# A change to a kernel

A Trainium2 kernel in raw Bass. Each change is traced through the code before it is run; then its result is given, and at the end why.

## The inputs

From the reference program:

~~~python
kernel_name = 'mk_prb_d1_jaxref_r8_a4b6ab'
~~~

The reference program's inputs, by name, type and shape:

~~~text
L0_attn_hidden_states: float32 [4, 256, 256]
L0_attn_w_qkv: float32 [256, 8192]
L0_attn_w_z: float32 [256, 4096]
L0_attn_w_b: float32 [256, 32]
L0_attn_w_a: float32 [256, 32]
L0_attn_w_out: float32 [4096, 256]
L0_attn_conv_w: float32 [8192, 4]
L0_attn_dt_bias: float32 [32]
L0_attn_A_log: float32 [32]
L0_attn_norm_weight: float32 [128]
L0_ffn_router_w: float32 [256, 8]
L0_ffn_w1: float32 [8, 256, 1024]
L0_ffn_w2: float32 [8, 512, 256]
L0_ffn_w_gate: float32 [256, 1024]
L0_ffn_w_up: float32 [256, 1024]
L0_ffn_w_down: float32 [1024, 256]
~~~

## The kernel

This version passes the check below. Parts that the changes do not touch are left out, as marked.

~~~python
from contextlib import ExitStack
import concourse.bass as bass
from concourse import mybir
F32 = mybir.dt.float32
F32R = mybir.dt.float32r
I32 = mybir.dt.int32
U32 = mybir.dt.uint32
ALU = mybir.AluOpType
ACT = mybir.ActivationFunctionType
P = 128
B, S, D = 4, 256, 256
T = B * S
NT = T // P
KD = D // P
# ... lines 15 to 21 left out
NBLK = 2 + 2 * REP
# ... lines 23 to 35 left out
def build(nc, x, w_heads, w_out, w_b, w_a, dt_bias, A_log, norm_w, router_w, w_up, w_down, out):
# ... lines 37 to 40 left out
    with ExitStack() as ctx:
        def sb(name, shape, dt=F32, where=ctx):
            return where.enter_context(nc.sbuf_tensor(name, shape, dt))
        def sem(name, where=ctx):
            return where.enter_context(nc.semaphore(name))
        acc = sb("acc", [P, NT, D])
        xhi = sb("xhi", [P, KD, T], F32R)
        xlo = sb("xlo", [P, KD, T], F32R)
# ... lines 49 to 57 left out
        wraw = sb("wraw", [P, KD * NBLK * P + (2 + REP) * KS])
        whi = [sb("whi0", [P, KD, NBLK * P], F32R)]
        wlo = [sb("wlo0", [P, KD, NBLK * P], F32R)]
        taps = [sb("taps0", [P, 2 + REP, KS])]
        with ExitStack() as shared_only:
            w1hi = sb("w1hi", [P, KD, 2 * F], F32R, shared_only)
            w1lo = sb("w1lo", [P, KD, 2 * F], F32R, shared_only)
        kq = sb("kq", [P, B, 2, S])
        sqk = sb("sqk", [P, B, 2, S])
# ... lines 67 to 76 left out
        pj_full = sem("proj_full")
# ... lines 78 to 80 left out
        sq_made = sem("kq_squares_made")
        turned = sem("key_sums_turned")
        small = sem("key_scales")
        cross_made = sem("cross_decay_made")
        decay_made = sem("decay_made")
        v_full = sem("rv_full")
        v_free = sem("rv_emptied")
        ys_out = [sem(f"block_out_written{i}") for i in range(2)]
        head_w_in = sem("head_weights_in")
        head_w_hi = sem("head_hi_made")
        head_w_lo = sem("head_lo_made")
        NB = 2 * T // P + E - 1
        xs_dram = nc.dram_tensor("xs_scratch", (NB * P, D), F32).ap()
        ys_dram = nc.dram_tensor("ys_scratch", (NB * P, D), F32).ap()
        with ExitStack() as c2:
            w1a = sb("w1a", [P, E, KD, 2 * F], F32, c2)
            w2a = sb("w2a", [P, E, FJ, D], F32, c2)
            sg = [sb(f"sg{i}", [P, 512], F32, c2) for i in range(2)]
            xn = sb("xn", [P, NT, D], F32, c2)
            soft = sb("soft", [P, 4, S], F32, c2)
            ratio = sb("ratio", [P, S], F32, c2)
            egx = sb("egx", [P, EC], F32, c2)
            wrb = sb("wrb", [P, KD, E + HV], F32, c2)
            wa = sb("wa", [P, KD, HV], F32, c2)
            dtb = sb("dtb", [P, 1], F32, c2)
            alog = sb("alog", [P, 1], F32, c2)
            nega = sb("nega", [P, 1], F32, c2)
            nw = sb("nw", [P, 1], F32, c2)
# ... lines 109 to 113 left out
            iota_i = sb("iota_i", [P, NB], I32, c2)
            iota_f = sb("iota_f", [P, NB], F32, c2)
# ... lines 116 to 125 left out
            upto = sb("upto", [P, E, NT], F32, c2)
            over = sb("over", [P, E, E], F32, c2)
            nblk = sb("nblk", [P, E], F32, c2)
            blkend = sb("blkend", [P, E], F32, c2)
            place = sb("place", [P, NT, E], F32, c2)
            posf = sb("posf", [P, 2 * NT], F32, c2)
            past = sb("past", [P, NB, E], F32, c2)
            bexpf = sb("bexpf", [P, NB], F32, c2)
            bexp = sb("bexp", [P, NB], I32, c2)
            xT = hid[:, 0:KD, :]
            xsT = [sb(f"xsT{i}", [P, KD, P], F32, c2) for i in range(2)]
            hb = [soft[:, 2 * i:2 * i + 2, :].rearrange("p a s -> p (a s)") for i in range(2)]
            hbT = [w2s[:, 0, 2 * i:2 * i + 2, :].rearrange("p a d -> p (a d)") for i in range(2)]
            yb = [hid[:, 0, i * D:(i + 1) * D] for i in range(2)]
            pg = [c2.enter_context(nc.psum_tensor(f"pg{i}", [P, 512], F32)) for i in range(2)]
            pu = [c2.enter_context(nc.psum_tensor(f"pu{i}", [P, 512], F32)) for i in range(2)]
            pd = [c2.enter_context(nc.psum_tensor(f"pd{i}", [P, 512], F32)) for i in range(2)]
            pf = pd[1][:].rearrange("p (b s) -> p b s", b=2)
            px = [c2.enter_context(nc.psum_tensor(f"px{i}", [P, 512], F32)) for i in range(2)]
            pT = [bank[:] for bank in pg + pu]
# ... lines 146 to 152 stand in the diff
            expert_in = sem("expert_weights_in", c2)
            dve = sem("setup_dve_done", c2)
            act = sem("setup_act_done", c2)
            pool = sem("setup_pool_done", c2)
            pe = sem("setup_pe_done", c2)
            acc_in = sem("acc_made", c2)
            route = sem("routing_step", c2)
            counted = sem("slots_counted", c2)
            decay = sem("decay_step", c2)
            decay_act = sem("decay_act_step", c2)
            eg_out = sem("decays_out", c2)
# ... lines 164 to 167 left out
            silu_done = sem("silu_done", c2)
            h_made = sem("hidden_made", c2)
# ... lines 170 to 178 left out
            y_made = sem("block_out_made", c2)
            DVE_XN, ACT_STD = 2 * NT + 4, 1
            ACT_XT, ACT_XHI = ACT_STD + 4, ACT_STD + 8
            N_LO = DVE_XN + 4
            SHARED = [(s, j, half) for s in range(ES) for half in range(2) for j in range(FJ)]
            NS = len(SHARED)
            ROUTED = 16 + 2 * NT
            N_ABS, N_SP = 2, 17
            FIRST, SCANS = (14, 15, 16, 17), (7, 8, 9, 10)
            def first_piece(q):
                return q % 2, q // 2
# ... lines 190 to 196 stand in the diff
                        if s == 0:
                            sp.dma_start(wrb[:, :, 0:E], router_w.rearrange("(k p) e -> p k e", p=P)).then_inc(small_in, 16)
                            sp.dma_start(wrb[:, :, E:], w_b.rearrange("(k p) e -> p k e", p=P)).then_inc(small_in, 16)
                            sp.dma_start(wa[:], w_a.rearrange("(k p) e -> p k e", p=P)).then_inc(small_in, 16)
                            for b in range(B):
                                rows = slice(b * HV, (b + 1) * HV)
                                sp.dma_start(dtb[rows], dt_bias.rearrange("(h o) -> h o", o=1)).then_inc(small_in, 16)
                                sp.dma_start(alog[rows], A_log.rearrange("(h o) -> h o", o=1)).then_inc(small_in, 16)
                            sp.dma_start(nw[:], norm_w.rearrange("(h o) -> h o", o=1)).then_inc(small_in, 16)
                    for e in range(E - ES):
                        sp.dma_start(w1a[:, e], w_up[e]).then_inc(expert_in, 16)
                        sp.dma_start(w2a[:, e], w_down[e]).then_inc(expert_in, 16)
                        if e == 1:
                            sp.wait_ge(pool, 6)
                            for h in range(D // P):
                                sp.dma_start(xs_dram.rearrange("(j p) d -> p j d", p=P)[:, :, h * P:(h + 1) * P],
                                             start[:, S:EC].unsqueeze(1).to_broadcast([P, NB, P])).then_inc(blank, 16)
# ... lines 214 to 221 left out
                    for j in range(NT):
                        sp.dma_start(xn[:, j % NT, :], xs_dram[j * P:(j + 1) * P]).then_inc(xs_in[j % NT], 16)
# ... lines 224 to 232 left out
                    for j in range(NB):
                        if j + NT < NB:
                            sp.wait_ge(xt_full, j + 1)
                            sp.dma_start(xn[:, j % NT, :], xs_dram[(j + NT) * P:(j + NT + 1) * P]).then_inc(xs_in[j % NT], 16)
# ... lines 237 to 239 left out
                    for j in range(NB - 4, NB):
# ... lines 241 to 243 left out
                def _(gp):
                    gp.memset(start[:], 0.0).then_inc(pool, 1)
                    gp.memset(ones[:], 1.0).then_inc(pool, 1)
                    gp.memset(every[:], 1.0).then_inc(pool, 1)
                    gp.iota(iota_i[:], pattern=[[1, NB]], base=0, channel_multiplier=0).then_inc(pool, 1)
                    gp.wait_ge(pool, 1)
                    for tile in (start[:, 0:P], start[:, P:S]):
                        gp.affine_select(out=tile, in_=tile, compare_op=ALU.not_equal, fill=1.0, base=0,
                                         pattern=[[-1, P]], channel_multiplier=1).then_inc(pool, 1)
                    gp.wait_ge(pool, 3)
                    gp.affine_select(out=earlier[:], in_=every[:], compare_op=ALU.is_gt, fill=0.0, base=0,
                                     pattern=[[1, P]], channel_multiplier=-1).then_inc(pool, 1)
                    gp.memset(full[:], 1.0).then_inc(pool, 1)
# ... lines 257 to 263 stand in the diff
                        if s:
                            gp.wait_ge(u_full, s * NS // ES)
                        if s == 0:
                            gp.wait_ge(dve, DVE_XN)
                        gp.tensor_tensor(w1lo[:], w1a[:, E - ES + s], w1hi[:].bitcast(F32), ALU.subtract).then_inc(w_lo, 1)
                    split(0)
                    gp.wait_ge(blank, 16 * (D // P))
                    gp.wait_ge(route, ROUTED)
                    for i in range(2 * NT):
                        gp.indirect_dma_start(out=xs_dram, out_offset=bass.IndirectOffsetOnAxis(ap=posi[:, i:i + 1], axis=0),
                                              in_=xn[:, i % NT, :], in_offset=None).then_inc(scattered, 16)
                    split(1)
                    gp.wait_ge(head_w_in, 16)
                    gp.tensor_copy(taps[0][:], wraw[:, KD * NBLK * P:].rearrange("p (c k) -> p c k", k=KS)).then_inc(head_w_lo, 1)
                    gp.wait_ge(head_w_hi, 1)
                    gp.tensor_tensor(wlo[0][:], wraw[:, 0:KD * NBLK * P].rearrange("p (k f) -> p k f", k=KD),
                                     whi[0][:].bitcast(F32), ALU.subtract).then_inc(head_w_lo, 1)
                @block.scalar
                def _(a):
                    def hi(s):
                        a.wait_ge(shared_in[s], 32)
                        if s:
                            a.wait_ge(u_full, s * NS // ES)
# ... lines 287 to 293 left out
                    for n in range(4):
                        a.copy(xhi[:, n // 2, (n % 2) * 512:(n % 2 + 1) * 512], pT[n]).then_inc(act, 1)
# ... lines 296 to 299 left out
                    for n, (s, j, half) in enumerate(SHARED):
                        if n == NS // ES:
                            hi(1)
                        a.wait_ge(g_full, n + 1)
                        if n > 1:
                            a.wait_ge(h_made, n - 1)
                        a.activation(sg[n % 2][:], pg[n % 2][:], ACT.Silu).then_inc(silu_done, 1)
# ... lines 307 to 315 left out
                        elif n == 10:
                            a.wait_ge(decay, N_SP)
                            a.activation(egx[:, P:EC], soft[:, 3, :], ACT.Exp, scale=nega[:]).then_inc(decay_act, 1)
                            a.activation(egx[:, 0:P], soft[:, 3, P:S], ACT.Exp, scale=nega[:]).then_inc(decay_act, 1)
                    a.wait_ge(head_w_in, 16)
                    a.copy(whi[0][:], wraw[:, 0:KD * NBLK * P].rearrange("p (k f) -> p k f", k=KD)).then_inc(head_w_hi, 1)
# ... lines 322 to 326 left out
                    def first_tap(q):
                        a.wait_ge(pj_full, q + 1)
# ... lines 329 to 333 left out
                    def first_silu(q):
                        a.wait_ge(conv_step, 3 * (q + 1))
                        blk, half = first_piece(q)
                        a.activation(kq[:, 2 * half:2 * half + 2, 1 - blk, :], conv[q % 2], ACT.Silu).then_inc(silu_made, 1)
                    for j in range(NB):
                        a.wait_ge(g_full, NS + j + 1)
                        a.wait_ge(h_made, NS + j - 1)
                        a.activation(sg[j % 2][:], pg[j % 2][:], ACT.Silu).then_inc(silu_done, 1)
# ... lines 342 to 351 left out
                        if j in SCANS:
                            i = SCANS.index(j)
                            a.wait_ge(decay_made, 2 * i + 2)
                            for r in range(REP):
                                a.activation(eg[:, r, i, S:EC], eg[:, r, i, S:EC], ACT.Copy,
                                             scale=eg[:, r, i, S - 1:S]).then_inc(cross_made, 1)
                    turned_hidden(NB - 1)
                @block.vector
                def _(v):
# ... lines 361 to 380 left out
                    def locate():
# ... lines 382 to 391 left out
                        v.tensor_tensor(past[:], iota_f[:].unsqueeze(2).to_broadcast([P, NB, E]),
                                        blkend[:].unsqueeze(1).to_broadcast([P, NB, E]), ALU.is_ge)
# ... lines 394 to 411 left out
                    def softplus(part):
# ... lines 413 to 432 left out
                            assert done[0] == N_SP, done
                        else:
                            v.wait_ge(decay_act, 4)
                            v.memset(egx[:, P:P + 1], 0.0).then_inc(decay, 1)
                            v.tensor_tensor_scan(egx[:, S:EC], egx[:, S:EC], start[:, S:EC], 1.0, ALU.mult, ALU.add).then_inc(decay, 1)
                    def add(n):
                        v.wait_ge(d_full, n + 1)
                        if n == 0:
                            v.wait_ge(acc_in, 1)
                        if n >= NT // 2:
                            v.wait_ge(d_added, n - NT // 2 + 1)
# ... lines 444 to 451 stand in the diff
                        v.bn_aggr(mv[:, t, :], st[:, t, :]).then_inc(dve, 1)
                    v.wait_ge(dve, 2 * NT)
                    v.tensor_scalar(rstd[:], mv[:, :, 1], EPS_LN, None, ALU.add).then_inc(dve, 1)
                    v.wait_ge(act, ACT_STD)
                    v.reciprocal(rstd[:], rstd[:]).then_inc(dve, 1)
                    v.wait_ge(dve, 2 * NT + 2)
                    v.wait_ge(acc_in, 1)
# ... lines 459 to 465 stand in the diff
                        v.wait_ge(act, ACT_XT + n + 1)
                        v.tensor_tensor(xlo[:, n // 2, (n % 2) * 512:(n % 2 + 1) * 512], pT[n],
                                        xhi[:, n // 2, (n % 2) * 512:(n % 2 + 1) * 512].bitcast(F32),
                                        ALU.subtract).then_inc(dve, 1)
                    v.wait_ge(pe, 5)
                    v.wait_ge(small_in, 12 * 16)
                    choose()
                    v.tensor_scalar(nwneg[:], nw[:], -1.0, None, ALU.mult).then_inc(dve, 1)
                    for n, (s, j, half) in enumerate(SHARED):
                        v.wait_ge(u_full, n + 1)
                        v.wait_ge(silu_done, n + 1)
                        if half == 0 and j == 0 and s:
                            v.wait_ge(d_full, 2)
                        if half == 1 and j == 0 and s:
                            v.wait_ge(d_full, 4)
                        v.tensor_tensor(hid[:, j, half * 512:(half + 1) * 512], pu[n % 2][:], sg[n % 2][:], ALU.mult).then_inc(h_made, 1)
# ... lines 482 to 491 left out
                    def turned_rows(j):
                        v.wait_ge(xt_full, j + 1)
                        if j > 1:
                            v.wait_ge(u_full, NS + j - 1)
                        v.tensor_copy(xsT[j % 2][:], px[0][:, 0:D].rearrange("p (k t) -> p k t", k=KD)).then_inc(xt_made, 1)
# ... lines 497 to 501 left out
                    def first_conv(q):
                        v.wait_ge(tap_made, q + 1)
                        for s in range(1, KS):
                            if s > 1:
                                v.wait_ge(conv_step, 3 * q + s - 1)
                            y = conv[q % 2][:, :, s:S]
                            v.scalar_tensor_tensor(out=y, in0=pf[:, :, 0:S - s],
                                                   scalar=taps[0][:, first_piece(q)[0], KS - 1 - s:KS - s], in1=y,
                                                   op0=ALU.mult, op1=ALU.add).then_inc(conv_step, 1)
                    def scan(i):
                        v.wait_ge(eg_in, 16)
                        for r in range(REP):
                            decay_row = eg[:, r, i, 0:S]
                            v.tensor_tensor_scan(decay_row, decay_row, start[:, 0:S], 0.0, ALU.mult, ALU.add).then_inc(decay_made, 1)
                    def first_scales():
# ... lines 517 to 521 left out
                        v.tensor_scalar(sqe[0][:].rearrange("p (b c) -> p b c", c=2), sums[:, :, 0, :], EPS_L2, EPS_RMS * P,
                                        ALU.add, ALU.mult).then_inc(v_free, 1)
# ... lines 524 to 534 left out
                    for j in range(NB):
                        v.wait_ge(u_full, NS + j + 1)
                        v.wait_ge(silu_done, NS + j + 1)
                        if j > 1:
                            v.wait_ge(ht_full, j - 1)
                        v.tensor_tensor(hb[j % 2], pu[j % 2][:], sg[j % 2][:], ALU.mult).then_inc(h_made, 1)
                        if j + 2 < NB:
                            turned_rows(j + 2)
                        if j >= 2:
                            result(j - 2)
                        if j in FIRST:
                            first_conv(FIRST.index(j))
                        if j in SCANS:
                            scan(SCANS.index(j))
                        if j == FIRST[3] + 3:
                            first_scales()
                    result(NB - 2)
                    result(NB - 1)
# ... lines 553 to 560 stand in the diff
                        ins.then_inc(pe, 1)
                    te.wait_ge(small_in, 12 * 16)
                    te.wait_ge(act, ACT_XT)
                    for t in range(NT):
                        for k in range(KD):
                            ins = te.matmul(pL[:, t, :], xT[:, k, t * P:(t + 1) * P], wrb[:, k, :],
                                            start=(k == 0), stop=(k == KD - 1))
                    ins.then_inc(pe, 1)
                    for k in range(KD):
                        for b in range(B):
                            ins = te.matmul(pA[b * HV:(b + 1) * HV], wa[:, k, :], xT[:, k, b * S:(b + 1) * S],
                                            start=(k == 0), stop=(k == KD - 1), tile_position=(0, b * HV))
# ... lines 573 to 575 left out
                    def up(n):
                        s, j, half = SHARED[n]
                        cols = slice(half * 512, (half + 1) * 512)
                        if n % (NS // ES) == 0:
                            te.wait_ge(w_hi, s + 1)
                            te.wait_ge(w_lo, s + 1)
                        for bank, f0, made, released in ((pg, 0, g_full, silu_done), (pu, F, u_full, h_made)):
                            if n > 1:
                                te.wait_ge(released, n - 1)
                            for k in range(KD):
                                w = (slice(None), k, slice(f0 + j * P, f0 + (j + 1) * P))
                                te.matmul(bank[n % 2][:], w1hi[w], xhi[:, k, cols], start=(k == 0), stop=False)
                                te.matmul(bank[n % 2][:], w1hi[w], xlo[:, k, cols], start=False, stop=False)
                                ins = te.matmul(bank[n % 2][:], w1lo[w], xhi[:, k, cols], start=False, stop=(k == KD - 1))
                            ins.then_inc(made, 1)
                    def down(n):
                        s, half = n // (NT // 2), n % (NT // 2) // 2
# ... lines 593 to 595 left out
                        te.wait_ge(h_made, s * NS // ES + (half + 1) * FJ)
# ... lines 597 to 604 left out
                    def turn_rows(j):
# ... lines 606 to 610 left out
                        for k in range(KD):
                            ins = te.transpose(px[0][:, k * P:(k + 1) * P], xn[:, j % NT, k * P:(k + 1) * P], ident)
                        ins.then_inc(xt_full, 1)
                    def block_up(j, e):
                        te.wait_ge(xt_made, j + 1)
                        for bank, f0, made, released in ((pg, 0, g_full, silu_done), (pu, F, u_full, h_made)):
                            te.wait_ge(released, NS + j - 1)
                            for k in range(KD):
                                ins = te.matmul(bank[j % 2][:], xsT[j % 2][:, k, :],
                                                w1a[:, bass.ds(e, 1), k, f0:f0 + F].rearrange("p o f -> p (o f)"),
                                                start=(k == 0), stop=(k == KD - 1))
                            ins.then_inc(made, 1)
                    def turn_hidden(j):
                        te.wait_ge(h_made, NS + j + 1)
# ... lines 625 to 642 left out
                    def first_project(q):
# ... lines 644 to 648 left out
                        blk, half = first_piece(q)
                        bank, cols = pf.rearrange("p b s -> p (b s)"), slice(half * 512, (half + 1) * 512)
                        for k in range(KD):
                            w = (slice(None), k, slice(blk * P, (blk + 1) * P))
                            te.matmul(bank, whi[0][w], xhi[:, k, cols], start=(k == 0), stop=False)
                            te.matmul(bank, whi[0][w], xlo[:, k, cols], start=False, stop=False)
                            ins = te.matmul(bank, wlo[0][w], xhi[:, k, cols], start=False, stop=(k == KD - 1))
                        ins.then_inc(pj_full, 1)
                    def first_sums():
                        te.wait_ge(conv_step, 12)
                        te.wait_ge(sq_made, 1)
                        for c in range(0, P, C32):
                            ins = te.matmul(pf[c:c + C32].rearrange("p b s -> p (b s)"), ones[:],
# ... lines 662 to 667 stand in the diff
                    te.matmul(pR[:, 0:NT * E], earlier[:], either[:], start=True, stop=True)
                    te.matmul(pR[:, NT * E:2 * NT * E], every[:], either[:], start=True, stop=True).then_inc(counted, 1)
                    for n in range(2, 8):
                        up(n)
                    for n in range(4):
                        down(n)
                    for n in range(8, 16):
                        up(n)
                    down(4)
                    down(5)
                    turn_rows(0)
# ... lines 679 to 683 left out
                    for j in range(NB + 2):
                        if j < NB:
                            own[j] = te.value_load(bexp[0:1, j:j + 1], min_val=0, max_val=E - 1)
                            block_up(j, own[j])
                        if 1 <= j <= NB:
                            turn_hidden(j - 1)
                        if j + 2 < NB:
                            turn_rows(j + 2)
                        if j >= 2:
                            block_down(j - 2, own[j - 2])
                        if j in FIRST:
# ... lines 695 to 700 stand in the diff
            taps = taps + [sb("taps1", [P, 2 + REP, KS], F32, c3)]
            wo = sb("wo", [P, REP, D], F32, c3)
            vT = sb("vT", [P, REP, T], F32, c3)
            gated = sb("gated", [P, REP, T], F32, c3)
            sq = sb("sq", [P, BH, S], F32, c3)
            zs = sb("zs", [P, REP, T], F32, c3)
            vn = sb("vn", [P, NM, P], F32, c3)
            ssk = sb("ssk", [P, NT], F32, c3)
            nm = [sb(f"nm{i}", [P, BH, 2 * EC], F32, c3) for i in range(2)]
            NEAR, SECOND, FAR = S, 2 * S, 2 * S + P
            halves = [w2s[:, 0].rearrange("p f d -> p (f d)"), hid[:, 0, :]]
# ... lines 712 to 714 left out
            rbt = halves[0][:, 0:C32 * HR].rearrange("p (c i) -> p c i", i=HR)
            rb = rows[:, 0:HR * C32].rearrange("p (i c) -> p i c", c=C32)
            prod = rows[:, HR * C32:]
            t64 = halves[1][0:C64].rearrange("p (h m j) -> p h m j", h=2, j=C32)
            rf = sb("rf", [P, NM, P], F32, c3)
            zz = sb("zz", [P, NM, P], F32, c3)
            p2 = zz[C64:P, :, 0:C64]
            p1 = sb("p1", [P, NM, C32], F32, c3)
            tc2 = p1[C64:C64 + C32].rearrange("p m x -> p (m x)").rearrange("p (h m i) -> p h m i", h=2, i=HR)
            osum = sq[:, 0:2, :].rearrange("p m (t x) -> p (m t) x", x=C32)
            f2 = sb("f2", [P, NT, REP], F32, c3)
            fr = sb("fr", [P, NT, REP], F32, c3)
            yg = [sq[:].rearrange("p m s -> p (m s)")[:, i * D:(i + 1) * D] for i in range(NT)]
            yg += [gated[:].rearrange("p r t -> p (r t)")[:, i * D:(i + 1) * D] for i in range(NT)]
            pj = [c3.enter_context(nc.psum_tensor(f"pj{i}", [P, 2, S], F32)) for i in range(3)]
            rg = [c3.enter_context(nc.psum_tensor(f"rg{i}", [P, 512], F32)) for i in range(5)]
            wo_in = sem("w_out_in", c3)
            z_made = sem("z_made", c3)
            o_turned = sem("output_sums_turned", c3)
            sk_made = sem("key_norms_made", c3)
            kk_full = sem("kk_full", c3)
            nm_made = sem("nm_made", c3)
            blocks_out_sem = sem("blocks_out", c3)
            r_out = sem("inverse_blocks_out", c3)
            rb_in = sem("blocks_in", c3)
            elim = sem("elimination_step", c3)
            back_odd = sem("odd_inverse_blocks_in", c3)
            back_even = sem("even_inverse_blocks_in", c3)
            rt_out = sem("turned_inverse_blocks_out", c3)
# ... lines 744 to 752 left out
            out_sem = sem("out_written", c3)
            NELIM = 2 * (C32 - 1) + 4
            ORDER = ("SO P4 Z0 SQ Z1 K0 K1 OUT0 Z2 P5 Z3 K2 OUT1 OUT2 P6 P7 LA1 K3 LA2 OUT3 OUT4 LB1 OUT5 LB2 P0 OUT6 "
                     "U1_0 U1_1 N21_0 N21_1 P1 U2_0 P2 P3 U2_1 VT0 OUT7 O0 VT1 O1 O2 O3 VT2 VT3").split()
            ORDER_A = ("SQ SO P4 E0 Z0 E1 Z1 P5 E2 Z2 W SK S4 LA1 E3 P6 LA2 Z3 S5 LB1 P7 S6 LB2 U1_0 P0 U1_1 S7 P1 S0 P2 "
                       "U2_0 U2_1 S1 P3 O0 VT0 O1 VT1 S2 O2 O3 VT2 S3 VT3").split()
            ORDER_V = ("SO D0 D1 SQ P4 K0 D2 OUT0 K1 P5 OUT1 K2 D3 OUT2 K3 P6 OUT3 OUT4 OUT5 P7 OUT6 N21_0 P0 N21_1 P1 "
                       "P2 OUT7 P3 O0 O1 O2 O3").split()
            RING_A, RING_V = ("LA1", "LA2", "LB1", "LB2", "U1", "U2", "VT"), ("SQ", "N21", "O", "SO", "OUT")
# ... lines 762 to 766 left out
            FRONT = {"P", "S", "SQ", "SK", "K", "D", "E", "VT", "MIX"}
            TAIL = {"SO", "OUT"}
            OWN = {
                -1: (
                    ("K0 K1 K2 K3 P4 P5 P6 P7 P0 P1 VT0 VT1 VT2 P2 VT3 P3").split(),
                    ("W P4 P5 S4 P6 S5 SK P7 S6 P0 S7 P1 S0 VT0 P2 VT1 S1 P3 VT2 VT3 S2 S3").split(),
                    ("K0 K1 K2 K3 P4 P5 P6 P7 P0 P1 P2 P3").split(),
                ),
                0: (
                    ("Z0 Z1 P4 P5 SQ Z2 K0 P6 Z3 K1 K2 P7 P0 LA1 K3 LA2 LB1 P1 LB2 U1_0 U1_1 N21_0 N21_1 P2 U2_0 U2_1 "
                     "VT0 P3 O0 VT1 O1 VT2 O2 O3 VT3").split(),
                    ("E0 Z0 P4 SQ Z1 S4 P5 S5 E1 P6 E2 W Z2 E3 SK S6 Z3 P7 LA1 LA2 S7 LB1 LB2 U1_0 U1_1 P0 P1 S0 U2_0 P2 "
                     "U2_1 VT0 S1 O0 P3 O1 VT1 O2 S2 O3 VT2 S3 VT3").split(),
                    ("D0 P4 D1 D2 P5 SQ D3 K0 P6 K1 K2 P7 K3 MIX N21_0 N21_1 P0 P1 P2 O0 P3 O1 O2 O3").split(),
                ),
                NG - 3: (
                    ("SO Z0 P4 Z1 SQ Z2 K0 OUT0 K1 OUT1 Z3 OUT2 P5 P6 P7 LA1 K2 OUT3 LA2 K3 LB1 OUT4 OUT5 LB2 P0 OUT6 "
                     "U1_0 U1_1 N21_0 P1 N21_1 U2_0 P2 U2_1 P3 VT0 OUT7 VT1 O0 O1 O2 O3 VT2 VT3").split(),
                    ("SQ Z0 E0 Z1 P4 Z2 E1 SO Z3 P5 W E2 LA1 S4 E3 LA2 P6 LB1 S5 LB2 P7 S6 U1_0 P0 U1_1 SK S7 P1 U2_0 S0 "
                     "P2 S1 U2_1 P3 VT0 VT1 S2 O0 O1 O2 O3 VT2 S3 VT3").split(),
                    ("D0 SO D1 SQ P4 K0 OUT0 OUT1 D2 K1 D3 OUT2 P5 K2 OUT3 K3 P6 OUT4 OUT5 P7 OUT6 N21_0 P0 N21_1 P1 P2 "
                     "OUT7 P3 O0 O1 O2 O3").split(),
                ),
                NG - 2: (
                    ("P4 Z0 SO SQ Z1 P5 K0 K1 K2 K3 LA1 Z2 OUT0 P6 OUT1 OUT2 Z3 OUT3 OUT4 LA2 P7 LB1 OUT5 OUT6 LB2 U1_0 "
                     "U1_1 N21_0 N21_1 OUT7 U2_0 U2_1 VT0 VT1 O0 O1 O2 VT2 VT3 O3").split(),
                    ("P4 SQ SO E0 Z0 E1 S4 Z1 P5 E2 E3 LA1 S5 P6 Z2 Z3 LA2 SK LB1 LB2 U1_0 U1_1 U2_0 P7 S6 U2_1 S7 VT0 "
                     "O0 O1 VT1 O2 VT2 VT3 O3").split(),
                    ("D0 D1 SO P4 SQ D2 D3 K0 K1 K2 K3 P5 OUT0 P6 OUT1 OUT2 OUT3 OUT4 OUT5 OUT6 N21_0 N21_1 P7 OUT7 O0 "
# ... lines 796 to 809 left out
            class Iteration:
                def __init__(self, b, behind):
# ... lines 812 to 817 left out
                    pieces, ring_a, ring_v = ([i for i in self.items_te if kind(i) in kinds] for kinds in (("P", "Z"), RING_A, RING_V))
# ... lines 819 to 824 left out
                    for i in pieces:
                        self.pbank[i] = pj[len(PIECES) % 3]
# ... lines 827 to 837 left out
                def v(self, item):
                    return self.vbase + self.vpos[item] + 1
# ... lines 840 to 850 left out
            def piece_of(it, item):
                if kind(item) == "Z":
# ... lines 853 to 855 left out
            def col(half_):
                return slice(half_ * 512, (half_ + 1) * 512)
            block = c3.enter_context(nc.Block())
            @block.sync
            def _(sp):
# ... lines 861 to 868 left out
                def load_w_out(n, it):
                    sp.wait_ge(v_free, it.v("OUT7"))
# ... lines 871 to 913 left out
                def run(it):
                    b = it.b
                    if "W" in it.items_a:
                        load_weights(b + 2)
                    if "LA1" in it.items_a:
                        blocks_back(b, it)
                    if "K3" in it.items_v:
                        if b != NG - 2:
                            blocks_out(b + 1, 1 - it.odd)
                        blocks_over(b + 1)
                        if "W" in it.items_a:
                            load_decays(b + 2)
                    if "OUT7" in it.vpos and "O3" in it.vpos:
# ... lines 927 to 936 stand in the diff
            def _(gp):
                def split_lo(n, par, it):
                    gp.wait_ge(head_w_in, 16 * n + 16)
                    if "Z3" in it.ppos:
                        gp.wait_ge(pj_full, it.p("Z3"))
                    at_least(gp, conv_step, 24, n, -24)
                    at_least(gp, elim, NELIM, n, -NELIM)
                    gp.tensor_copy(taps[par][:], wraw[:, KD * NBLK * P:].rearrange("p (c k) -> p c k", k=KS)).then_inc(head_w_lo, 1)
                    gp.wait_ge(head_w_hi, n + 1)
                    gp.tensor_tensor(wlo[par][:], wraw[:, 0:KD * NBLK * P].rearrange("p (k f) -> p k f", k=KD),
                                     whi[par][:].bitcast(F32), ALU.subtract).then_inc(head_w_lo, 1)
# ... lines 948 to 971 left out
                for i in range(2):
                    gp.wait_ge(ys_out[i], 16 * ((NB + 1 - i) // 2))
# ... lines 974 to 996 left out
            def _(a):
                def split_hi(n, par, it):
                    a.wait_ge(head_w_in, 16 * n + 16)
                    if "Z3" in it.ppos:
                        a.wait_ge(pj_full, it.p("Z3"))
                    a.copy(whi[par][:], wraw[:, 0:KD * NBLK * P].rearrange("p (k f) -> p k f", k=KD)).then_inc(head_w_hi, 1)
                def tap(it, item):
                    n, par, j = piece_of(it, item)
                    a.wait_ge(pj_full, it.p(item))
# ... lines 1006 to 1010 left out
                def silu(n, it, q):
                    a.wait_ge(conv_step, 24 * n + 3 * (q + 1))
                    if q < 4:
                        blk, half = piece(q)
                        at_least(a, kk_full, B, n, 0)
                        a.activation(kq[:, 2 * half:2 * half + 2, 1 - blk, :], conv[q % 2][:], ACT.Silu).then_inc(silu_made, 1)
# ... lines 1017 to 1020 left out
                def gate(it, item):
                    j = number(item)
                    at_least(a, v_free, 1, it.v_before("O3"), 0)
                    a.wait_ge(pj_full, it.p(item))
                    a.activation(zs[:, j // 2, col(j % 2)], it.pbank[item][:].rearrange("p b s -> p (b s)"),
                                 ACT.Silu).then_inc(z_made, 1)
                def run(it):
                    b, odd, items = it.b, it.odd, it.items_a
                    n, par = b + 1, 1 - odd
                    for item in items:
# ... lines 1031 to 1035 left out
                        elif k == "Z":
                            gate(it, item)
                        elif k == "S":
# ... lines 1039 to 1044 left out
                        elif k == "E":
                            i = number(item)
                            a.wait_ge(decay_made, 2 * B * n + 2 * i + 2)
                            for r in range(REP):
                                a.activation(eg[:, r, i, S:EC], eg[:, r, i, S:EC], ACT.Copy,
                                             scale=eg[:, r, i, S - 1:S]).then_inc(cross_made, 1)
# ... lines 1051 to 1091 left out
                        elif k == "O":
                            i = number(item)
                            a.wait_ge(v_full, it.v(item))
                            if i == 0 and "SO" in it.vpos:
                                a.wait_ge(v_free, it.v("SO"))
# ... lines 1097 to 1100 left out
                        elif item == "SO":
                            a.wait_ge(v_free, it.v(item))
# ... lines 1103 to 1106 left out
            def _(v):
                def convolve(it, item):
                    n, par, j = piece_of(it, item)
                    v.wait_ge(tap_made, 8 * n + j + 1)
                    for s in range(1, KS):
                        if s > 1:
                            v.wait_ge(conv_step, 24 * n + 3 * j + s - 1)
                        y = conv[j % 2][:, :, s:S]
                        v.scalar_tensor_tensor(out=y, in0=it.pbank[item][:, :, 0:S - s],
                                               scalar=taps[par][:, piece(j)[0], KS - 1 - s:KS - s], in1=y,
                                               op0=ALU.mult, op1=ALU.add).then_inc(conv_step, 1)
                def decays(n, b_):
                    if b_ == 0:
                        v.wait_ge(eg_in, 16 * n + 16)
                    for r in range(REP):
                        decay = eg[:, r, b_, 0:S]
                        v.tensor_tensor_scan(decay, decay, start[:, 0:S], 0.0, ALU.mult, ALU.add).then_inc(decay_made, 1)
                def key_scales(n, it, par):
# ... lines 1125 to 1130 left out
                    v.tensor_scalar(sqe[par][:].rearrange("p (b c) -> p b c", c=2), sums[:, :, 0, :], EPS_L2, EPS_RMS * P,
                                    ALU.add, ALU.mult).then_inc(v_free, 1)
# ... lines 1133 to 1138 left out
                def decayed(n, par, b_, it):
# ... lines 1140 to 1143 left out
                    for c, lo, w, at in ((0, 0, S, P), (1, SECOND, P, 0)):
# ... lines 1145 to 1150 left out
                def combine():
                    v.wait_ge(gathered, 2 * NT * 16)
                    for i in range(2 * NT):
# ... lines 1154 to 1156 left out
                        v.scalar_tensor_tensor(out=acc[:, t, :], in0=yg[i], scalar=s12[:, i // NT, t:t + 1],
                                               in1=acc[:, t, :], op0=ALU.mult, op1=ALU.add).then_inc(mixed, 1)
                    v.wait_ge(mixed, 2 * NT)
                def run(it):
                    b, odd, items = it.b, it.odd, it.items_v
                    n, par = b + 1, 1 - odd
                    if b >= 0:
                        v.wait_ge(v_free, it.vbase)
                    for item in items:
# ... lines 1166 to 1176 left out
                        elif k == "N21":
# ... lines 1178 to 1180 left out
                            v.tensor_tensor(part, it.bank[item][:].rearrange("p (m t) -> p m t", t=P), part, ALU.add).then_inc(v_free, 1)
                        elif k == "O":
# ... lines 1183 to 1188 left out
                            v.scalar_tensor_tensor(out=gated[:, :, i * S:(i + 1) * S],
                                                   in0=it.bank[item][:].rearrange("p (r s) -> p r s", r=2),
                                                   scalar=nwneg[:, 0:1], in1=zs[:, :, i * S:(i + 1) * S],
                                                   op0=ALU.mult, op1=ALU.mult).then_inc(v_free, 1)
                        elif item == "SO":
# ... lines 1194 to 1201 left out
                            ins.then_inc(v_free, 1)
                        elif k == "OUT":
# ... lines 1204 to 1210 left out
                            v.scalar_tensor_tensor(out=acc[:, t, :], in0=bank[:, 0:D], scalar=fr[:, t, 0:1], in1=acc[:, t, :],
                                                   op0=ALU.mult, op1=ALU.add).then_inc(acc_step, 1)
                            v.wait_ge(acc_step, NT * (b - 1) + t + 1)
                            v.scalar_tensor_tensor(out=acc[:, t, :], in0=bank[:, D:2 * D], scalar=fr[:, t, 1:2], in1=acc[:, t, :],
                                                   op0=ALU.mult, op1=ALU.add).then_inc(v_free, 1)
# ... lines 1216 to 1218 left out
            def _(te):
# ... lines 1220 to 1225 left out
                def project(it, item, before):
# ... lines 1227 to 1232 left out
                    blk, half = piece(j)
                    bank, cols = it.pbank[item][:].rearrange("p b s -> p (b s)"), col(half)
                    for k in range(KD):
                        w = (slice(None), k, slice(blk * P, (blk + 1) * P))
                        te.matmul(bank, whi[par][w], xhi[:, k, cols], start=(k == 0), stop=False)
                        te.matmul(bank, whi[par][w], xlo[:, k, cols], start=False, stop=False)
                        ins = te.matmul(bank, wlo[par][w], xhi[:, k, cols], start=False, stop=(k == KD - 1))
                    ins.then_inc(pj_full, 1)
                def fill(it, user):
                    if it.users_behind[user]:
                        was, name = it.users_behind[user]
                        if name[0] == "K":
                            te.wait_ge(nm_made, 16 * (was.b + 1) + 4 * int(name[1]) + (2 if name[2] == "a" else 4))
                        elif name in was.apos:
                            te.wait_ge(a_free, was.a(name))
                        else:
                            te.wait_ge(v_free, was.v(name))
                    return it.bank[user]
                def across(par, m, first, size):
                    at = (FAR if m % 2 else NEAR) + first + size
                    return nm[par][first:first + size, m // 2, at:at + size]
                def run(it):
                    b, odd, items = it.b, it.odd, it.items_te
# ... lines 1256 to 1263 stand in the diff
                            for c in range(0, P, C32):
                                ins = te.matmul(bank[c:c + C32, :], ones[:],
                                                sqk[:].rearrange("p b w (c x) -> p (b w c) x", x=P)[:, :, c:c + C32],
                                                start=True, stop=True, tile_position=(0, c))
                            ins.then_inc(v_full, 1)
                        elif k == "K":
                            i = number(item)
                            te.wait_ge(silu_made, 8 * n + 2 + i // 2 * 2)
                            bank = fill(it, f"K{i}a")
                            te.matmul(bank[:], kq[:, i, 1, 0:P], kq[:, i, :, :].rearrange("p w s -> p (w s)"), start=True, stop=True)
                            bank = fill(it, f"K{i}b")
                            te.matmul(bank[:, 0:S].rearrange("p (w s) -> p w s", w=2), kq[:, i, 1, P:S], kq[:, i, :, P:S],
# ... lines 1276 to 1285 left out
                        elif item == "LA1":
# ... lines 1287 to 1291 left out
                            for m in range(NM):
                                c = slice(m * C32, (m + 1) * C32)
# ... lines 1294 to 1298 left out
                        elif item == "LA2":
# ... lines 1300 to 1302 left out
                            for m in range(NM):
                                c = slice(m * C32, (m + 1) * C32)
# ... lines 1305 to 1329 left out
                        elif k in ("U1", "U2"):
                            i, c = number(item), int(k == "U2")
                            if c == 1:
                                te.wait_ge(v_free, it.v(f"N21_{i}"))
# ... lines 1334 to 1340 left out
                        elif k == "N21":
# ... lines 1342 to 1344 left out
                            for q in range(4):
                                s = 4 * i + q
                                ins = te.matmul(bank[:, q * P:(q + 1) * P], nm[odd][:, s, NEAR + P:NEAR + S], zz[:, s, :], start=True, stop=True)
                            ins.then_inc(v_full, 1)
                        elif k == "O":
# ... lines 1350 to 1352 left out
                            for r in range(REP):
                                s = i * REP + r
                                te.matmul(bank[:, r * S:(r + 1) * S], zz[:, s, :], nm[odd][:, s, 0:S], start=True, stop=False)
                                ins = te.matmul(bank[:, r * S + P:(r + 1) * S], zz[:, BH + s, :], nm[odd][:, s, SECOND:FAR],
# ... lines 1357 to 1366 left out
                        elif k == "OUT":
# ... lines 1368 to 1376 left out
def kernel(L0_attn_hidden_states, L0_attn_w_qkv, L0_attn_w_z, L0_attn_w_b, L0_attn_w_a, L0_attn_w_out, L0_attn_conv_w,
# ... lines 1378 to 1382 left out
    def blocks(w, first, count):
        w = np.asarray(w)[:, first * P:(first + HK * count) * P]
        return w.reshape(KD, P, HK, count, P).transpose(2, 1, 0, 3, 4)
# ... lines 1386 to 1395 left out
    w_up = np.concatenate([np.asarray(L0_ffn_w1), shared]).reshape(EA, KD, P, 2 * F).transpose(0, 2, 1, 3)
# ... lines 1397 to 1407 left out
    out = nc.dram_tensor("out", (B, S, D), F32, kind="ExternalOutput").ap()
# ... lines 1409 to 1411 left out
~~~

## The check

Each version is built for the chip and then run in the instruction-level simulator with its race detector on. The run must end, and the outputs must be finite and agree with the reference within bounds. A version can fail by a data race, a semaphore race, a deadlock, NaN or inf, wrong values, a read of memory that it has not written, or a refusal by the build. The simulator fills memory that was never written with NaN and refuses most reads of bytes that still belong to an earlier tile.

## Change 1, to the kernel above

~~~diff
--- before.py
+++ after.py
@@ -146,7 +146,7 @@
             pL = pd[0][:, 0:NT * (E + HV)].rearrange("p (t e) -> p t e", e=E + HV)
             pA = px[0][:, 0:S]
             pR = px[1]
-            x_in = sem("x_in", c2)
+            x_in = [sem(f"x_in{i}", c2) for i in range(2)]
             small_in = sem("small_in", c2)
             blank = sem("blank_rows_out", c2)
             shared_in = [sem(f"shared_weights_in{i}", c2) for i in range(ES)]
@@ -190,7 +190,9 @@
             with nc.Block() as block:
                 @block.sync
                 def _(sp):
-                    sp.dma_start(xn[:], x.rearrange("b (h p) d -> p (b h) d", p=P)).then_inc(x_in, 16)
+                    for h in range(2):
+                        sp.dma_start(xn[:, 4 * h:4 * h + 4, :], x.rearrange("b (h p) d -> p (b h) d", p=P)[:, 4 * h:4 * h + 4, :]
+                                     ).then_inc(x_in[h], 16)
                     for s in range(ES):
                         sp.dma_start(w1a[:, E - ES + s], w_up[E + s]).then_inc(shared_in[s], 16)
                         sp.dma_start(w2s[:, s], w_down[E + s]).then_inc(shared_in[s], 16)
@@ -257,7 +259,8 @@
                     gp.memset(within[:], 1.0).then_inc(pool, 1)
                     gp.wait_ge(pool, 9)
                     gp.memset(within[:, :, 0:1], 0.0).then_inc(pool, 1)
-                    gp.wait_ge(x_in, 16)
+                    for h in range(2):
+                        gp.wait_ge(x_in[h], 16)
                     gp.tensor_copy(acc[:], xn[:]).then_inc(acc_in, 1)
                     def split(s):
                         gp.wait_ge(w_hi, s + 1)
@@ -444,8 +447,9 @@
                         t = 2 * n % NT
                         v.tensor_tensor(acc[:, t:t + 2, :].rearrange("p t d -> p (t d)"), pd[n % 2][:],
                                         acc[:, t:t + 2, :].rearrange("p t d -> p (t d)"), ALU.add).then_inc(d_added, 1)
-                    v.wait_ge(x_in, 16)
                     for t in range(NT):
+                        if t % 4 == 0:
+                            v.wait_ge(x_in[t // 4], 16)
                         v.bn_stats(st[:, t, :], xn[:, t, :]).then_inc(dve, 1)
                     for t in range(NT):
                         v.wait_ge(dve, t + 1)
@@ -459,7 +463,7 @@
                     for t in range(NT):
                         ins = v.tensor_scalar(xn[:, t, :], xn[:, t, :], mv[:, t, 0:1], rstd[:, t:t + 1],
                                               ALU.subtract, ALU.mult)
-                        if t >= NT - 2:
+                        if t % 4 == 3:
                             ins.then_inc(dve, 1)
                     for n in range(4):
                         v.wait_ge(pe, n + 1)
@@ -553,8 +557,9 @@
                 @block.tensor
                 def _(te):
                     te.wait_ge(pool, 6)
-                    te.wait_ge(dve, DVE_XN)
                     for n in range(4):
+                        if n < 2:
+                            te.wait_ge(dve, DVE_XN - 1 + n)
                         for t in range(4):
                             ins = te.transpose(pT[n][:, t * P:(t + 1) * P],
                                                xn[:, (n % 2) * 4 + t, (n // 2) * P:(n // 2 + 1) * P], ident)
@@ -662,6 +667,15 @@
                                             sqk[:].rearrange("p b w (c x) -> p (b w c) x", x=P)[:, :, c:c + C32],
                                             start=True, stop=True, tile_position=(0, c))
                         ins.then_inc(v_full, 1)
+                    def late_piece(q, bank):
+                        blk, half = q // 2, q % 2
+                        for k in range(KD):
+                            w = (slice(None), k, slice(blk * P, (blk + 1) * P))
+                            cols = slice(half * 512, (half + 1) * 512)
+                            te.matmul(bank[:], whi[0][w], xhi[:, k, cols], start=(k == 0), stop=False)
+                            te.matmul(bank[:], whi[0][w], xlo[:, k, cols], start=False, stop=False)
+                            ins = te.matmul(bank[:], wlo[0][w], xhi[:, k, cols], start=False, stop=(k == KD - 1))
+                        ins.then_inc(pj_full, 1)
                     up(0)
                     up(1)
                     te.wait_ge(route, 2 * NT + 5)
@@ -695,6 +709,12 @@
                             first_project(FIRST.index(j))
                         if j == FIRST[3] + 2:
                             first_sums()
+                        if j == NB:
+                            te.wait_ge(silu_done, NS + NB)
+                            late_piece(4, pg[0])
+                    late_piece(5, pg[1])
+                    te.wait_ge(h_made, NS + NB)
+                    late_piece(6, pu[0])
         with ExitStack() as c3:
             whi = whi + [sb("whi1", [P, KD, NBLK * P], F32R, c3)]
             wlo = wlo + [sb("wlo1", [P, KD, NBLK * P], F32R, c3)]
@@ -927,10 +947,10 @@
                         load_w_out(b, it)
                     if "OUT7" in it.vpos and "O3" not in it.vpos:
                         out_v = out.rearrange("b (h p) d -> p (b h) d", p=P)
-                        for t in range(0, NT, 4):
-                            sp.wait_ge(v_free, it.v(f"OUT{t + 3}"))
-                            sp.dma_start(out_v[:, t:t + 4, :], acc[:, t:t + 4, :]).then_inc(out_sem, 16)
-                        sp.wait_ge(out_sem, 32)
+                        for t in range(0, NT, 2):
+                            sp.wait_ge(v_free, it.v(f"OUT{t + 1}"))
+                            sp.dma_start(out_v[:, t:t + 2, :], acc[:, t:t + 2, :]).then_inc(out_sem, 16)
+                        sp.wait_ge(out_sem, 64)
                 for it in ITERATIONS:
                     run(it)
             @block.gpsimd
@@ -1256,8 +1276,10 @@
                     n, par = b + 1, 1 - odd
                     for item in items:
                         k = kind(item)
-                        if k in ("P", "Z"):
+                        if k in ("P", "Z") and not (b == -1 and item in ("P4", "P5", "P6")):
                             project(it, item, it.pieces_behind[item])
+                        elif k == "P":
+                            continue
                         elif item == "SQ":
                             bank = fill(it, item)
                             te.wait_ge(sq_made, n + 1)
~~~

### Trace

1. Hunks in order:
   - `x_in` becomes two semaphores.
   - The load of `xn` becomes two DMAs, rows 0..3 and 4..7, one semaphore each.
   - GpSimd waits on both before copying `xn` to `acc`.
   - VectorE waits on `x_in[t // 4]` at t=0 and t=4.
   - The normalised rows increment `dve` at t=3 and t=7 instead of t=6 and t=7.
   - TensorE waits on `dve` at `DVE_XN - 1` before n=0 and `DVE_XN` before n=1.
   - `late_piece(q, bank)` is defined: a projection with `whi[0]`, `wlo[0]`, `xhi`, `xlo` and an increment of `pj_full`.
   - It is called for pieces 4, 5, 6 into `pg[0]`, `pg[1]`, `pu[0]` at the end of the first TensorE program.
   - The output goes out in four DMAs, with `out_sem` awaited at 64.
   - Iteration -1 skips `project` for P4, P5, P6.

2. Input load. T=1024, so NT=8. The DMAs write `xn[:, 0:4, :]` and `xn[:, 4:8, :]`, which are disjoint and cover all eight rows. Each semaphore gets one increment of 16 and is awaited at 16. The Trainium skill's page on DMA says that only the full count shows that all data landed; one semaphore per transfer meets that. `bn_stats` at t=0..3 reads the first half after `x_in[0]`, and t=4..7 the second half after `x_in[1]`. The GpSimd copy waits on both.

3. Can normalisation overwrite `xn` before the copy to `acc`? VectorE has `v.wait_ge(acc_in, 1)` before the normalising loop, and `acc_in` is on the copy itself. That closes the question.

4. `dve` counts. Statistics and aggregates give 2*NT = 16, the add makes 17 and the reciprocal 18. Then t=3 makes 19 and t=7 makes 20, and `DVE_XN` = 2*8+4 = 20. Transpose group n=0 reads rows 0..3 and waits for 19; n=1 reads rows 4..7 and waits for 20; n=2 and n=3 follow on TensorE with 20 already seen. All these increments come from VectorE, whose queue the skill gives as strict FIFO, so 19 cannot come from t=7. GpSimd's wait on `DVE_XN` keeps its meaning.

5. Output. range(0, 8, 2) gives t=0, 2, 4, 6, so four DMAs and 64 in total. The DMA at t=0 waits for `it.v("OUT1")`. OUT0 precedes OUT1 in the printed VectorE orders, and `v_free` is on the second multiply-add of each. Rows t and t+1 are final; the last wait covers all four DMAs.

6. Late pieces, first context. Is `pg[0]` still being read by ScalarE? `silu_done` at NS + NB counts every Silu of the shared and routed parts, so both `pg` banks are released before `late_piece(4, pg[0])` and `late_piece(5, pg[1])`. VectorE is the reader of `pu`, and `te.wait_ge(h_made, NS + NB)` stands before piece 6. No bank is written under a reader.

7. Could these waits stall? At j=NB TensorE has issued `block_up(NB-1)`, `turn_hidden(NB-1)` and `block_down(NB-2)`. The last Silu needs `g_full` at NS+NB and `h_made` at NS+NB-2. The last hidden product needs `u_full`, `silu_done` and `ht_full` at NB-2. None of these comes from a later TensorE instruction, as far as printed lines show, so no cycle is visible.

8. Operands and counts. Each bank gets 512 fp32 columns, exactly one 2 KiB bank. The first matmul has start=(k == 0), and the rest accumulate within that bank. `first_project` uses the same `whi[0]`, `wlo[0]`, `xhi` and `xlo` earlier on this queue; its waits are left out. `first_project` brings `pj_full` to 4, and the late pieces to 5, 6, 7, in the order P4, P5, P6 of iteration -1. Removing three increments there and adding three here balances. The skipped `project` also drops any waits that it made for these pieces; lines 1227 to 1232 are left out.

9. Who reads the results? In the second context `convolve` takes `it.pbank[item]`, with `self.pbank[i] = pj[len(PIECES) % 3]`, and `tap` waits on `pj_full`. These are `pj[0]`, `pj[1]`, `pj[2]`, newly allocated in `c3` by `nc.psum_tensor(f"pj{i}", [P, 2, S], F32)`. The writes went to `pg0`, `pg1`, `pu0`, entered in `c2`, which closes before `c3` opens.

10. Do the addresses agree? `c2` opens pg0, pg1, pu0, pu1, pd0, pd1, px0, px1, eight banks in all. `c3` opens pj0..pj2 and rg0..rg4, again eight. If allocation restarts from the first bank, pj0, pj1, pj2 lie on pg0, pg1, pu0. If `PIECES` starts empty, P4, P5, P6 take pj0, pj1, pj2. The bytes would then hold the right values; the initial `PIECES` is not printed.

11. Does any line write `pj[0..2]` under that name before the first reads? The sole writer of a P piece in `c3` is `project`, and the changed condition skips it for P4, P5, P6. So the first reader of `pj0` finds bytes last written through `pg0`, a tensor already released. The check refuses most reads of bytes that still belong to an earlier tile. In the other parts traced, data crossing the context boundary sits in outer tensors such as `kq`, `xhi`, `acc` and `whi0`. This hand-over through released PSUM tensors is new.

12. Weighing. The input, `dve` and output changes close on their counts, and the late matmuls are ordered against the old bank readers. The remaining fault is certain on every schedule if ownership is judged by tensor: the tap of P4 reads `pj0` with no write to it. If only addresses count, the values would probably be right. The forecast is a refused read of another tile's data in the second block.

Verdict before the run: it reads memory that it has not written, or goes out of bounds (chance of passing: 36 in 100).

### Result

The version read memory that it had not written, or went out of bounds.

~~~text
RuntimeError: Attempt to read data for psum tensor pj0 (id: 9) accessed memory that's potentially conflicting with
  - pg0 (line 140, 
~~~

## Trying a fix

Step 11 names this fault: the message, cut after pg0, has a read through pj0 meeting bytes of pg0 (line 140). The three banks need one owner that outlives c2, reached by pg, pu and pj alike; that covers P5 and P6 too.

~~~diff
--- before.py
+++ after.py
@@ -90,4 +90,5 @@
         head_w_hi = sem("head_hi_made")
         head_w_lo = sem("head_lo_made")
+        piece_banks = [ctx.enter_context(nc.psum_tensor(f"piece{i}", [P, 512], F32)) for i in range(3)]
         NB = 2 * T // P + E - 1
         xs_dram = nc.dram_tensor("xs_scratch", (NB * P, D), F32).ap()
@@ -138,6 +139,6 @@
             hbT = [w2s[:, 0, 2 * i:2 * i + 2, :].rearrange("p a d -> p (a d)") for i in range(2)]
             yb = [hid[:, 0, i * D:(i + 1) * D] for i in range(2)]
-            pg = [c2.enter_context(nc.psum_tensor(f"pg{i}", [P, 512], F32)) for i in range(2)]
-            pu = [c2.enter_context(nc.psum_tensor(f"pu{i}", [P, 512], F32)) for i in range(2)]
+            pg = piece_banks[0:2]
+            pu = [piece_banks[2], c2.enter_context(nc.psum_tensor("pu1", [P, 512], F32))]
             pd = [c2.enter_context(nc.psum_tensor(f"pd{i}", [P, 512], F32)) for i in range(2)]
             pf = pd[1][:].rearrange("p (b s) -> p b s", b=2)
@@ -747,5 +748,5 @@
             yg = [sq[:].rearrange("p m s -> p (m s)")[:, i * D:(i + 1) * D] for i in range(NT)]
             yg += [gated[:].rearrange("p r t -> p (r t)")[:, i * D:(i + 1) * D] for i in range(NT)]
-            pj = [c3.enter_context(nc.psum_tensor(f"pj{i}", [P, 2, S], F32)) for i in range(3)]
+            pj = [bank[:].rearrange("p (b s) -> p b s", b=2) for bank in piece_banks]
             rg = [c3.enter_context(nc.psum_tensor(f"rg{i}", [P, 512], F32)) for i in range(5)]
             wo_in = sem("w_out_in", c3)
~~~

The late matmuls and the readers of P4, P5 and P6 now use the same three tensors, alive through both blocks. The bank total stays eight in each context: 3 + 5 and 3 + 5. The mapping of P4 to pj[0] is likely, since pj0 is the tensor refused. The remaining risks are a left-out line that needs a tensor where pj now holds a view, and any left-out waits of the skipped project calls; both look small. Chance of passing: 82 in 100.

The patched version passed the check.

The pass confirms that one owner per bank ends the refusal, and bears out P4, P5 and P6 on `pj[0]` to `pj[2]`, which the forecast guessed from left-out lines; it was not run on a chip. The patch mends the ownership that the check refuses. Instructions, waits and their order stay as they were, so if the banks already coincided, which is likely, a chip does the same before and after the patch, and only the check is quieted. No part of the change is given up; three banks only stay held through both contexts.

## Why change 1 failed

The check judges a PSUM read by the tensor that it names: bytes last written through a tensor of a closed context still belong to that tensor, even at the same address. Before the change `project` wrote these pieces inside `c3`, through `it.pbank[item]`, the name that `convolve` reads; the lines in which `tap` would read it are left out.

A chip keeps PSUM bytes whatever the program calls them; the Trainium skill's page on PSUM says that nothing resets the data within a process. If all three banks coincide, which is likely, a chip would read the right values.

The trace in hindsight. Step 11 decided the case, with step 9 supplying the two sets of names. Recounted: `dve` 16, 17, 18, 19, 20; output DMAs 4 times 16 is 64; `pj_full` 4 to 7; eight banks in each context.

Step 10 guessed that allocation restarts from the first bank and that `PIECES` starts empty. The message settles only that the first of the three banks overlaps. The patched version keeps the order of the pieces and passes, which bears out the mapping. Step 12 left open whether ownership goes by tensor or by address; the message settles it by tensor. Steps 7 and 8 rested partly on left-out lines; the patched version keeps those waits and shows no deadlock.

To carry over. When work is moved ahead of a context boundary, check that the tensor written is the same live allocation that the later code reads, and not merely one expected at the same PSUM bank.
